# A change to a kernel

A Trainium2 kernel in raw Bass. Each change is traced through the code before it is run; then its result is given, and at the end why.

## The inputs

The reference program's inputs, by name, type and shape:

~~~text
L0_attn_x: float32 [2, 2048, 256]
L0_attn_Wq: float32 [256, 256]
L0_attn_bq: float32 [256]
L0_attn_Wk: float32 [256, 256]
L0_attn_bk: float32 [256]
L0_attn_Wv: float32 [256, 256]
L0_attn_bv: float32 [256]
L0_attn_Wo: float32 [256, 256]
L0_attn_bo: float32 [256]
L0_ffn_wqkv: float32 [2, 256, 1536]
L0_ffn_q_scale: float32 [2, 64]
L0_ffn_k_scale: float32 [2, 64]
L0_ffn_wo: float32 [2, 512, 256]
L0_ffn_ln_g: float32 [2, 256]
L0_ffn_ln_b: float32 [2, 256]
L0_ffn_w1: float32 [2, 256, 1364]
L0_ffn_b1: float32 [2, 1364]
L0_ffn_w2: float32 [2, 682, 256]
L0_ffn_b2: float32 [2, 256]
~~~

## The kernel

This version passes the check below. Parts that the changes do not touch are left out, as marked.

~~~python
from contextlib import ExitStack
import concourse.bass as bass
import numpy as np
from concourse import mybir
F32 = mybir.dt.float32
BF16 = mybir.dt.bfloat16
F32R = mybir.dt.float32r
ACT = mybir.ActivationFunctionType
ALU = mybir.AluOpType
AX = mybir.AxisListType
P = 128
B, T, C = 2, 2048, 256
NT = B * T // P
TB = T // P
H1, D1 = 16, 16
NH = B * H1
NC = C // P
EPS = 1e-5
def identities(nc, block, ident, made):
    @block.gpsimd
    def _(pool):
        nc.gpsimd.memset(ident[:], 0.0).then_inc(made, 1)
        pool.wait_ge(made, 1)
        nc.gpsimd.affine_select(out=ident[:], in_=ident[:], compare_op=ALU.not_equal, fill=1.0,
# ... lines 25 to 27 left out
SPLIT_ROWS = 3 * D1
# ... lines 29 to 35 left out
LEAD = 5
OPENING = TB + LEAD
AHEAD = OPENING * BLOCKS + 1
# ... lines 39 to 48 left out
class Stacks:
    def __init__(self, nc, ctx, qk_dram):
        sb = lambda n, s, d=F32: ctx.enter_context(nc.sbuf_tensor(n, s, d))
        sem = nc.alloc_semaphore
# ... lines 53 to 55 left out
        self.q_minus = sb("q_minus_first", [P, OPENING, P], F32R)
        self.minus_ones_made, self.q_minus_made = sem("minus_ones_made"), sem("q_minus_made")
        self.for_max_loaded, self.for_scores_loaded = ([sem(f"{name}_loaded{slot}") for slot in range(BODY)] for name in ("for_max", "for_scores"))
    def load(self, sp, n, row0, loaded):
        for stack, what, parts in ((self.q, 0, (0, 1, 0)), (self.k, 1, (0, 0, 1))):
            for i, part in enumerate(parts):
                sp.dma_start(stack[row0 + i * D1:row0 + (i + 1) * D1, n % BODY, :].bitcast(F32), self.qk_dram[what, part, n]).then_inc(loaded[n % BODY], 16)
class Division:
    def __init__(self, nc, ctx, stacks):
        sem = nc.alloc_semaphore
# ... lines 66 to 68 left out
        self.inverse = stacks.q_minus[:, 0:TB].rearrange("p t c -> p (t c)").bitcast(F32)
# ... lines 70 to 86 left out
def project_phase(nc, ins, x_sb, VO, qk_dram, ident, stacks, qkT_stored):
    with ExitStack() as ctx:
        sb = lambda n, s, d=F32: ctx.enter_context(nc.sbuf_tensor(n, s, d))
        ps = lambda n, s, d=F32: ctx.enter_context(nc.psum_tensor(n, s, d))
        sem = nc.alloc_semaphore
# ... lines 92 to 94 left out
        w_sb = VO[:, 0, 0:NC * 3 * C].rearrange("p (k n) -> p k n", k=NC)
        w_hi, w_lo = sb("wqkv1_hi", [P, NC, 3 * C], F32R), sb("wqkv1_lo", [P, NC, 3 * C], F32R)
        bias_sb = sb("bqkv1_sb", [P, 3 * C])
        bias_parts = sb("bqkv1_parts", [P, 3 * C], F32R)
# ... lines 99 to 107 left out
        xn = sb("xn0", [P, 4, C])
        xT_hi, xT_lo = sb("xT0_hi", [P, 2, C], F32R), sb("xT0_lo", [P, 2, C], F32R)
        qk = sb("qk0", [P, 2, 2 * C])
        qk_cos = sb("qk_cos", [P, 2, 2 * C])
        qk_sin = sb("qk_sin", [P, 2, 2 * C])
# ... lines 113 to 126 left out
        stored = qkT_stored
        LOW_ROW = 32
        CHUNKS = (slice(0, 1), slice(1, 4), slice(4, TB), slice(TB, NT))
        FIRST_OF_CHUNK = {chunk.start: c for c, chunk in enumerate(CHUNKS)}
        V1 = VO[:, 1:].rearrange("p c t -> p (c t)").rearrange("p (n t d) -> p n t d", t=TB, d=D1)
        x_tiles = ins["x"].rearrange("b (t p) c -> p b t c", p=P)
# ... lines 133 to 136 left out
        identities(nc, block, ident, ident_made)
        @block.sync
        def _(sp):
# ... lines 140 to 142 left out
            for g in range(NT // GROUP):
                b, tokens = g * GROUP // TB, slice(g * GROUP % TB * P, (g * GROUP % TB + GROUP) * P)
                sp.wait_ge(qkT_split, GROUP * (g + 1))
                for part, tile in enumerate((hiT, loT)):
                    for c in range(4):
                        heads = slice(b * H1 + c % 2 * (H1 // 2), b * H1 + (c % 2 + 1) * (H1 // 2))
                        rows = qk_dram[c // 2, part, heads].rearrange("h d t -> (h d) t")
                        sp.dma_start(rows[:, tokens], tile[:, g % 2, c].bitcast(F32)).then_inc(stored[g % 2], 16)
# ... lines 151 to 153 left out
                if g in (TB // GROUP, TB // GROUP + 1):
                    n = g - TB // GROUP
                    sp.wait_ge(stacks.minus_ones_made, n + 1)
                    stacks.load(sp, n, 0, stacks.for_scores_loaded)
                    stacks.load(sp, n, SECOND, stacks.for_max_loaded)
        @block.vector
        def _(dve):
            for t in steps:
# ... lines 162 to 170 left out
                if t == -1:
                    dve.wait_ge(w_rounded, 2)
                    nc.vector.tensor_tensor(w_lo[:], w_sb, w_hi[:], ALU.subtract)
                    rows = slice(LOW_ROW, LOW_ROW + 32)
                    nc.vector.tensor_tensor(bias_parts[rows], bias_sb[rows], bias_parts[rows], ALU.subtract).then_inc(w_split, 1)
                if exists(t + 1):
                    s = (t + 1) % 2
                    dve.wait_ge(xT_rounded, t + 2)
                    nc.vector.tensor_tensor(xT_lo[:, s], psT[:, s, 0:C], xT_hi[:, s], ALU.subtract).then_inc(xT_split, 1)
# ... lines 180 to 196 left out
                if exists(t - 2):
# ... lines 198 to 202 left out
                    nc.vector.tensor_tensor(loT[:, g % 2, :, at * P:(at + 1) * P], psR[:, v % 2].rearrange("p (c t) -> p c t", c=4),
                                            hiT[:, g % 2, :, at * P:(at + 1) * P], ALU.subtract).then_inc(qkT_split, 1)
        @block.gpsimd
        def _(pool):
# ... lines 207 to 214 left out
            for n in range(BODY):
                nc.gpsimd.memset(stacks.k[SECOND // 2:SECOND, n].bitcast(F32), -1.0).then_inc(stacks.minus_ones_made, 1)
                pool.wait_ge(stacks.minus_ones_made, n + 1)
            def negate(i):
                n, start, stop = Q_MINUS_PIECES[i]
                rows = slice(0, SPLIT_ROWS)
                pool.wait_ge(stacks.for_scores_loaded[n], 16 * LOADS)
                nc.gpsimd.tensor_scalar(stacks.q_minus[rows, n * TB + start:n * TB + stop], stacks.q[rows, n, start * P:stop * P].rearrange("p (t c) -> p t c", c=P).bitcast(F32),
                                        -1.0, None, ALU.mult).then_inc(stacks.q_minus_made, 1)
                pool.wait_ge(stacks.q_minus_made, i + 1)
# ... lines 225 to 244 left out
        def _(pe):
# ... lines 246 to 250 left out
            for t in steps:
                if exists(t + 1):
                    pe.wait_ge(xn_made, t + 2)
                    for k in range(NC):
                        last = nc.tensor.transpose(psT[:, (t + 1) % 2, k * P:(k + 1) * P], xn[:, (t + 1) % 4, k * P:(k + 1) * P], ident[:])
                    last.then_inc(xT_in_psum, 1)
                if exists(t):
# ... lines 258 to 264 left out
                    for out, columns, done in ((psQK[:, s], slice(0, 2 * C), None), (psV[:, s, 0:C], slice(2 * C, 3 * C), proj_done)):
# ... lines 266 to 271 left out
                if exists(t - 2):
# ... lines 273 to 278 left out
                    for c in range(4):
                        last = nc.tensor.transpose(psR[:, v % 2, c * P:(c + 1) * P], qk_rot[:, v % 2, c * P:(c + 1) * P], ident[:])
# ... lines 281 to 283 left out
        def _(act):
            act.dma_start(w_sb, ins["wqkv1"].rearrange("(k p) n -> p k n", p=P)).then_inc(weights_loaded, 16)
            act.dma_start(bias_sb[:], ins["bqkv1"].partition_broadcast(P)).then_inc(bias_loaded, 16)
            act.dma_start(cos_sb[:], ins["cos1"].rearrange("(t p) d -> p t d", p=P)).then_inc(cos_loaded, 16)
            act.dma_start(sin_sb[:], ins["sin1"].rearrange("(t p) (s d) -> p t s d", p=P, s=2)).then_inc(sin_loaded, 16)
            for t in steps:
                if exists(t + 1):
                    s = (t + 1) % 2
                    act.wait_ge(xT_in_psum, t + 2)
                    nc.scalar.copy(xT_hi[:, s], psT[:, s, 0:C]).then_inc(xT_rounded, 1)
# ... lines 294 to 302 left out
                if exists(t):
                    b, s = t // TB, t % 2
                    act.wait_ge(proj_done, t + 1)
                    if t >= 2:
                        act.wait_ge(sin_done, t - 1)
                    nc.scalar.copy(qk[:, s], psQK[:, s]).then_inc(qk_copied, 1)
                    nc.scalar.copy(V1[:, b * H1:(b + 1) * H1, t % TB, :], psV[:, s, 0:C].rearrange("p (h d) -> p h d", h=H1)).then_inc(v_copied, 1)
                if exists(t - 2):
                    v = t - 2
                    g, at = v // GROUP, v % GROUP
                    act.wait_ge(qkT_in_psum, v + 1)
                    if g >= 2 and at == 0:
                        act.wait_ge(stored[g % 2], 16 * STORES * (g // 2))
                    nc.scalar.copy(hiT[:, g % 2, :, at * P:(at + 1) * P], psR[:, v % 2].rearrange("p (c t) -> p c t", c=4)).then_inc(qkT_rounded, 1)
def make_mask(nc, pool, mask_sb):
    mask_made = nc.alloc_semaphore("mask_made")
    nc.gpsimd.memset(mask_sb[:], 0.0).then_inc(mask_made, 1)
    pool.wait_ge(mask_made, 1)
    for keys in (slice(0, P), slice(2 * P, 3 * P)):
        nc.gpsimd.affine_select(out=mask_sb[:, keys], in_=mask_sb[:, keys], compare_op=ALU.is_ge, fill=NO_KEY,
# ... lines 323 to 329 stand in the diff
        sem = nc.alloc_semaphore
        q_stack, k_stack, q_minus_first = stacks.q, stacks.k, stacks.q_minus
        pieces = sb("weight_pieces", [P, 3, PIECE])
        v_ones = sb("v_ones", [P, BODY, TB, VW])
        probs = sb("probs", [P, PROBS, 512])
        excess = probs[:, PROBS - BLOCKS:].rearrange("p (i k) c -> p i k c", i=2)
        raw_piece, piece_hi, piece_lo = pieces[:, 0], pieces[:, 1].bitcast(F32R), pieces[:, 2].bitcast(F32R)
        mx = sb("mx", [P, BODY, TB, 2])
        head_max = sb("head_max", [P, TB])
        m_parts = sb("m_parts", [P, P])
        m_rows = sb("m_rows", [2 * TB, P], F32R)
        o_stage = sb("o_stage", [P, 2, 512])
        scores = ps("scores", [P, BANKS1, 512])
        aux = ps("aux", [P, 2, 2, 512])
        pv = ps("pv", [P, 512])
        values = VO[:, 1:].rearrange("p c t -> p (c t)").rearrange("p (n t d) -> p n t d", t=TB, d=D1)
        outputs, inverse, outputs_moved = VO, division.inverse, division.outputs_moved
        consts_made = sem("consts_made")
        for_max_loaded, for_scores_loaded, q_minus_made = stacks.for_max_loaded, stacks.for_scores_loaded, stacks.q_minus_made
# ... lines 349 to 353 left out
        head_max_made, m_high_made, m_parts_made = sem("head_max_made"), sem("m_high_made"), sem("m_parts_made")
        rows_slot = SECOND, SECOND + SPLIT_ROWS
        max_rows = slice(*rows_slot)
        block = ctx.enter_context(nc.Block())
        MAXIMA = NH * TB * BLOCKS
        FIRST_ITEMS = 2 * OPENING
# ... lines 360 to 364 left out
        def count_units():
            unit = 0
            for t in range(OPENING):
# ... lines 368 to 385 left out
        def _(sp):
# ... lines 387 to 391 left out
            def move_outputs(n):
                c, place = n // CHUNK, n % CHUNK * D1
                sp.wait_ge(pv_copied, n + 1)
                for j in range(BLOCKS):
                    columns = slice(j * 512, (j + 1) * 512)
                    sp.dma_start(division.sums_dram[0, n:n + 1, columns], o_stage[VW * j + D1:VW * j + D1 + 1, n % 2]).then_inc(division.stored, 16)
                    sp.dma_start(outputs[place:place + D1, c, columns], o_stage[VW * j:VW * j + D1, n % 2]).then_inc(outputs_moved, 16)
            def prepare_weights(i):
                if 0 < i <= len(PIECES):
                    sp.wait_ge(weights.parts_split, i)
                    if i - 1 >= IN_PLACE:
                        width = weights.raw_piece(ins, i - 1).shape[-1]
                        for part, piece in enumerate((piece_hi, piece_lo)):
                            sp.dma_start(weights.stored_piece(i - 1, part), piece[:, 0:width].bitcast(F32)).then_inc(weights.parts_stored, 16)
                if i < len(PIECES):
                    source = weights.raw_piece(ins, i)
                    sp.dma_start(raw_piece[:, 0:source.shape[-1]], source).then_inc(weights.raw_loaded, 16)
            for parity in range(2):
                sp.wait_ge(qkT_stored[parity], 16 * STORES * (NT // GROUP // 2))
            load_rows(0)
            load_output_weights(sp)
            for n in range(NH):
                sp.wait_ge(head_begun, n + 1)
                if 1 < n + 1 < NH:
                    stacks.load(sp, n + 1, 0, for_scores_loaded)
                if n + 2 < NH:
                    stacks.load(sp, n + 2, SECOND, for_max_loaded)
                if n >= 2:
                    division.store_inverse(sp, n - 2)
# ... lines 421 to 424 left out
                if n >= 2:
                    division.spread_inverse(sp, n - 2)
                if n >= 1:
                    division.load_sums(sp, n - 1)
                    prepare_weights(n - 1)
                if n == TABLES_HEAD:
                    for p in range(2):
                        weights.load_tables(sp, ins, p)
                if n == TABLES_HEAD + 1:
                    weights.load_small(sp, ins)
            division.store_inverse(sp, NH - 2)
            move_outputs(NH - 1)
            division.spread_inverse(sp, NH - 2)
            division.load_sums(sp, NH - 1)
            sp.wait_ge(outputs_moved, 16 * BLOCKS * NH)
        @block.gpsimd
        def _(pool):
# ... lines 442 to 446 left out
            def maxima_and_values(n):
# ... lines 448 to 450 left out
                nc.gpsimd.tensor_tensor(out=m_parts[:, TB:2 * TB], in0=head_max[:], in1=m_parts[:, 0:TB], op=ALU.subtract).then_inc(m_parts_made, 1)
                nc.gpsimd.tensor_copy(v_ones[:, n % BODY, :, 0:D1], values[:, n]).then_inc(v_made, 1)
                pool.wait_ge(v_made, n + 1)
            def divide(c, j):
                columns = slice(j * 512, (j + 1) * 512)
                pool.wait_ge(division.inverse_loaded, 16 * CHUNK * (c + 1))
                pool.wait_ge(outputs_moved, 16 * BLOCKS * CHUNK * (c + 1))
                nc.gpsimd.tensor_tensor(out=outputs[:, c, columns], in0=outputs[:, c, columns], in1=inverse[:, columns], op=ALU.mult).then_inc(division.divided, 1)
            def split_piece(i):
                width = weights.raw_piece(ins, i).shape[-1]
                raw = raw_piece[:, 0:width]
                if i < IN_PLACE:
                    _, _, k, columns = PIECES[i]
                    hi, lo = weights.wqkv_hi[:, k, columns], weights.wqkv_lo[:, k, columns]
                else:
                    hi, lo = piece_hi[:, 0:width], piece_lo[:, 0:width]
                    if i > IN_PLACE:
                        pool.wait_ge(weights.parts_stored, 32 * (i - IN_PLACE))
                pool.wait_ge(weights.raw_loaded, 16 * (i + 1))
                nc.gpsimd.tensor_copy(hi, raw).then_inc(weights.part_high_made, 1)
                pool.wait_ge(weights.part_high_made, i + 1)
                nc.gpsimd.tensor_tensor(out=lo, in0=raw, in1=hi, op=ALU.subtract).then_inc(weights.parts_split, 1)
            for n in range(NH):
# ... lines 474 to 479 stand in the diff
                    pool.wait_ge(division.divided, BLOCKS * (n // CHUNK))
            make_mask(nc, pool, mask_sb)
        @block.tensor
        def _(pe):
            def score_for_max(t, keys, out):
                n, tile = divmod(t, TB)
                if (tile, keys) in ((0, 0), (0, 2)):
                    pe.wait_ge(for_max_loaded[n % BODY], 16 * LOADS * (n // BODY + 1))
                return nc.tensor.matmul(out, q_stack[max_rows, n % BODY, tile * P:(tile + 1) * P], k_stack[max_rows, n % BODY, keys * 512:(keys + 1) * 512],
                                        start=True, stop=True)
            def for_act(item):
                if item >= BANKS1:
                    pe.wait_ge(act_emptied, item - BANKS1 + 1)
                return scores[:, item % BANKS1]
            def for_dve(m):
                unit = unit_of[m]
                if m % 2 == 0 and unit >= 2:
                    pe.wait_ge(dve_emptied, unit - 1)
# ... lines 498 to 500 left out
            def maximum_rows(n):
                pe.wait_ge(m_parts_made, n + 1)
                pe.wait_ge(dve_emptied, rows_unit[n] - 1)
                nc.tensor.transpose(aux[:, rows_unit[n] % 2, 0, 0:P], m_parts[:], ident[:]).then_inc(dve_filled, 1)
# ... lines 505 to 513 left out
            def weigh(step, half):
# ... lines 515 to 520 left out
                columns = slice(half * HALF, (half + 1) * HALF)
# ... lines 522 to 526 left out
            def first_difference(t, k):
# ... lines 528 to 531 left out
                out, rows = for_act(2 * t + k), slice(0, SPLIT_ROWS)
                nc.tensor.matmul(out, q_stack[rows, n, tile * P:(tile + 1) * P], k_stack[rows, n, (2 + k) * 512:(3 + k) * 512], start=True, stop=False)
                for_dve(t * BLOCKS + k)
                nc.tensor.matmul(out, q_minus_first[rows, t], k_stack[rows, n, k * 512:(k + 1) * 512], start=False, stop=True).then_inc(act_filled, 1)
                nc.tensor.matmul(pv[:], q_stack[max_rows, n, tile * P:(tile + 1) * P], k_stack[max_rows, n, k * 512:(k + 1) * 512], start=True, stop=True)
            for t in range(OPENING):
# ... lines 538 to 558 left out
            pe.wait_ge(weights.parts_split, IN_PLACE)
            for _ in range(30):
                nc.tensor.matmul(aux[:, 0, 0], weights.wqkv_lo[:, 0, 0:P], weights.wqkv_lo[:, 0, 0:512], start=True, stop=True)
        @block.scalar
        def _(act):
# ... lines 564 to 568 left out
            def exponentiate(e):
# ... lines 570 to 572 left out
                if e == PROBS - BLOCKS:
                    act.wait_ge(dve_emptied, unit_of[(OPENING - 1) * BLOCKS] + 1)
                nc.scalar.activation(probs[:, e % PROBS], scores[:, item_of_exp(e) % BANKS1], ACT.Exp, scale=float(D1) ** -0.5).then_inc(act_emptied, 1)
            def copy_outputs(n):
                act.wait_ge(pv_done, TB * (n + 1))
                if n >= 2:
                    act.wait_ge(outputs_moved, 16 * BLOCKS * (n - 1))
                    act.wait_ge(division.stored, 16 * BLOCKS * (n - 1))
                nc.scalar.copy(o_stage[:, n % 2], pv[:]).then_inc(pv_copied, 1)
            for t in range(OPENING):
# ... lines 583 to 591 left out
        def _(dve):
# ... lines 593 to 612 left out
            dve.wait_ge(consts_made, 1)
            for t in range(OPENING):
                if t == FIRST_ROWS:
                    copy_rows(0)
                take_joined_maximum(t, 2 * t + 1)
                if t == TB:
                    larger_half(0)
            for step in range(STEPS):
                n, s = divmod(step, TB)
                for j in range(BLOCKS):
                    m = BLOCKS * step + j + AHEAD
                    if m < MAXIMA and m % 2 == 1:
                        take_maximum(m)
                    if (s, j) == (LARGER_STEP, 0) and n + 1 < NH:
                        larger_half(n + 1)
                    if rows_here(step, j):
                        copy_rows(n + 1)
                    if (s, j) == (4, 0) and n >= 2:
# ... lines 631 to 636 stand in the diff
INNER = H2 * D2
HID = 682
HW = HID // P
HR = P // 2
HC = HW + 1
assert HID % P <= HR
W1_CHUNKS = 2 * HW + 1
W1_COLUMNS = W1_CHUNKS * P
NO_KEY, NO_SCORE = 1e30, 3e38
PAIRS = ((0, 2), (1, 3), (4, 6), (5, 7))
PLACE = {h: (j, u) for j, pair in enumerate(PAIRS) for u, h in enumerate(pair)}
BANKS = 8
TILES = LAYERS * NT
PIECE = 512
PIECES = ([("wqkv2", l, k, slice(a, a + PIECE)) for l in range(LAYERS) for k in range(NC) for a in range(0, 3 * INNER, PIECE)]
          + [("w1", l, k, slice(a, min(a + PIECE, W1_COLUMNS))) for l in range(LAYERS) for k in range(NC) for a in range(0, W1_COLUMNS, PIECE)]
          + [("w2", l, None, slice(a, a + PIECE)) for l in range(LAYERS) for a in range(0, HC * C, PIECE)])
IN_PLACE = NC * 3 * INNER // PIECE
class Weights:
    def __init__(self, nc, ctx, stacks):
        sb = lambda n, s, d=F32: ctx.enter_context(nc.sbuf_tensor(n, s, d))
        sem = nc.alloc_semaphore
        self.nc = nc
        self.wqkv_parts = nc.dram_tensor("wqkv2_parts", (2, P, NC, 3 * INNER), F32).ap()
        self.w1_parts = nc.dram_tensor("w1_parts", (LAYERS, 2, P, NC, W1_COLUMNS), F32).ap()
        self.w2_parts = nc.dram_tensor("w2_parts", (LAYERS, 2, P, HC * C), F32).ap()
        self.wqkv_hi = sb("wqkv2_hi", [P, NC, 3 * INNER], F32R)
        self.wqkv_lo = sb("wqkv2_lo", [P, NC, 3 * INNER], F32R)
# ... lines 665 to 670 stand in the diff
        self.b1_dve = sb("b1_dve", [P, LAYERS, W1_CHUNKS])
        self.raw_loaded, self.part_high_made, self.parts_split, self.parts_stored = (sem(n) for n in ("raw_loaded", "part_high_made", "parts_split", "parts_stored"))
        self.b2_dram, self.b2_copied = nc.dram_tensor("b2_copy", (LAYERS, C), F32).ap(), sem("b2_copied")
        self.tables_loaded, self.small_loaded = [sem(f"tables2_loaded{i}") for i in range(2)], sem("small2_loaded")
        self.wqkv1_loaded, self.w1_loaded, self.wo_loaded, self.w2_loaded = (sem(n) for n in ("wqkv2_1_loaded", "w1_2_loaded", "wo2_loaded", "w2_loaded"))
    def place_wide(self, ctx, stacks):
        sb = lambda n, s, d=F32: ctx.enter_context(self.nc.sbuf_tensor(n, s, d))
        in_q = stacks.q[:].rearrange("p b t -> p (b t)")
        self.w1 = tuple(in_q[:, part * NC * W1_COLUMNS:(part + 1) * NC * W1_COLUMNS].rearrange("p (k n) -> p k n", k=NC) for part in range(2))
        self.wo = sb("wo2_sb", [P, INNER // P, C])
        self.w2 = tuple(sb(f"w2_{part}", [P, HC, C], F32R) for part in ("hi", "lo"))
    def raw_piece(self, ins, i):
        name, l, k, columns = PIECES[i]
        return ins[name][l][:, columns] if name == "w2" else ins[name][l].rearrange("(k p) n -> p k n", p=P)[:, k, columns]
    def stored_piece(self, i, part):
        name, l, k, columns = PIECES[i]
        if name == "w2":
            return self.w2_parts[l, part, :, columns]
        return self.wqkv_parts[part, :, k, columns] if name == "wqkv2" else self.w1_parts[l, part, :, k, columns]
# ... lines 690 to 695 stand in the diff
        eng.wait_ge(self.b2_copied, 16)
        eng.dma_start(self.b2, self.b2_dram.partition_broadcast(P)).then_inc(self.small_loaded, 16)
        for name, tile in (("ln_g", self.ln_g), ("ln_b", self.ln_b), ("b1", self.b1), ("b1", self.b1_dve)):
            eng.dma_start(tile[:], ins[name]).then_inc(self.small_loaded, 16)
    SMALL = 6 * 16
    def load_wo(self, eng, ins, l):
        eng.dma_start(self.wo[:], ins["wo2"][l].rearrange("(k p) n -> p k n", p=P)).then_inc(self.wo_loaded, 16)
    def load_w1(self, eng, l):
        for part in range(2):
            eng.dma_start(self.w1[part].bitcast(F32), self.w1_parts[l, part]).then_inc(self.w1_loaded, 16)
    def load_w2(self, eng, l):
        for part in range(2):
            eng.dma_start(self.w2[part][:].rearrange("p k n -> p (k n)").bitcast(F32), self.w2_parts[l, part]).then_inc(self.w2_loaded, 16)
    def load_first(self, eng, ins):
        self.load_wo(eng, ins, 0)
        eng.wait_ge(self.parts_stored, 32 * (len(PIECES) - IN_PLACE))
        self.load_w1(eng, 0)
        self.load_w2(eng, 0)
    def load_second_wqkv(self, eng):
        for part, place in enumerate((self.wqkv_hi, self.wqkv_lo)):
            eng.dma_start(place[:].bitcast(F32), self.wqkv_parts[part]).then_inc(self.wqkv1_loaded, 16)
def feed_forward_phase(nc, ins, weights, stacks, division, x_sb, outputs, spare, wo1_loaded, x1_dram, mask_sb, ident, out):
    with ExitStack() as ctx:
        sb = lambda n, s, d=F32: ctx.enter_context(nc.sbuf_tensor(n, s, d))
        sem = nc.alloc_semaphore
# ... lines 721 to 730 left out
        in_k = buffers_in(stacks.k[:].rearrange("p b t -> p (b t)"))
        wqkv_hi, wqkv_lo, (w1_hi, w1_lo), wo_sb, (w2_hi, w2_lo) = weights.wqkv_hi, weights.wqkv_lo, weights.w1, weights.wo, weights.w2
        qks_sb, cos_sb, sin_sb, b2_sb = weights.qk_scale, weights.tables[:, :, 0], weights.tables[:, :, 1], weights.b2
        lng_sb, lnb_sb, b1_sb, b1_dve = weights.ln_g, weights.ln_b, weights.b1, weights.b1_dve
        first_half, second_half = slice(0, T // 2), slice(T // 2, T)
# ... lines 736 to 742 left out
        tables_small = sb("tables_small3", [P, NC + 1, C])
# ... lines 744 to 756 left out
        wo1_sb, bo1_sb = spare[:, 0:NC], spare[:, NC]
        hn = spare[:, NC]
        y = spare[:, 0:NC].rearrange("p k (v t) -> p k v t", v=2)
        in_minus = buffers_in(stacks.q_minus[:].rearrange("p t c -> p (t c)"))
# ... lines 761 to 766 left out
        in_q = buffers_in(stacks.q[:].rearrange("p b t -> p (b t)")[:, 2 * NC * W1_COLUMNS:])
        x1_in = [space(2, C).bitcast(F32) for space in (in_q, in_k)]
        zeros = stacks.q_minus[0:1, OPENING - 1].bitcast(F32)
# ... lines 770 to 786 left out
        columns_made = sem("constant_columns_made")
# ... lines 788 to 795 left out
        joined = lambda k: slice(0 if outputs_exist(k) else 2, 4 if outputs_exist(k - 3) else 2)
# ... lines 797 to 807 left out
        current = lambda v: v % 4 // 2
        key_blocks = lambda v: (current(v),) if first(v) else (0, 1)
        block_slice = lambda v: slice(key_blocks(v)[0], key_blocks(v)[-1] + 1)
        x_pairs = x_sb[:].rearrange("p (b t) c -> p b t c", b=2)
        def finished_pair(t):
            v = t - 5
            return v // 2 if v % 2 == 0 and NT * (LAYERS - 1) <= v < TILES else None
        block = ctx.enter_context(nc.Block())
        @block.sync
        def _(sp):
            x1_pairs = x1_dram.rearrange("p (b t) c -> p b t c", b=2)
            out_pairs = out.rearrange("b (t p) c -> p b t c", p=P)
            def load_x1(f):
                if f >= 2:
                    sp.wait_ge(out_made, f - 1)
                sp.dma_start(x1_in[f % 2], x1_pairs[:, :, f]).then_inc(x1_loaded[f % 2], 16)
            def store(f):
                sp.wait_ge(out_made, f + 1)
                sp.dma_start(out_pairs[:, :, f], x_pairs[:, :, f]).then_inc(out_stored, 16)
            def shift(v):
                s = v % 4
                sp.wait_ge(x_mid_made, v + 1)
# ... lines 830 to 836 stand in the diff
            for k in range(PAIRS1):
                b, t = batch_of(k), first_of(k)
                sp.wait_ge(x1_made, k + 1)
                sp.dma_start(x1_pairs[:, b, t:t + 2], x_of(k)).then_inc(x1_stored[k % 3], 16)
            weights.load_first(sp, ins)
            for t in steps:
                if t % 2 == 1 and exists(t + 5):
                    p = (t + 5) // 2
                    sp.wait_ge(tables_made, 2 * (p - 1))
                    weights.load_tables(sp, ins, p)
                if t == 1:
                    for i in range(3):
                        sp.wait_ge(x1_stored[i], 16 * len(range(i, PAIRS1, 3)))
                    for f in range(2):
                        load_x1(f)
                p = finished_pair(t - 1)
                if p is not None:
                    f = p - NT // 2
                    store(f)
                    if f + 2 < NT // 2:
                        load_x1(f + 2)
                if exists(t + 1):
                    shift(t + 1)
            store(NT // 2 - 1)
            sp.wait_ge(out_stored, 16 * (NT // 2))
        @block.gpsimd
        def _(pool):
            nc.gpsimd.memset(minus_half, -0.5).then_inc(columns_made, 1)
            nc.gpsimd.memset(zero_col, 0.0).then_inc(columns_made, 1)
# ... lines 866 to 873 stand in the diff
                pool.wait_ge(weights.tables_loaded[p % 2], 32 * (p // 2 + 1))
                if p >= 2:
                    pool.wait_ge(cos_done, 4 * (p - 1))
                by_half = lambda a: a.rearrange("p a (s d) -> p a s d", s=2)
                for table, source, scales in ((cos_table, cos_sb, qks_sb), (sin_table, sin_sb, qks_swapped)):
                    nc.gpsimd.tensor_tensor(out=by_half(table[:, p % 2]), in0=source[:, p % 2].unsqueeze(2).to_broadcast([P, 2, 2, D2 // 2]),
                                            in1=by_half(scales[:, layer(2 * p)]), op=ALU.mult).then_inc(tables_made, 1)
            def normalise(v, j):
                pool.wait_ge(rsums_made, 4 * v + j + 1)
                p4 = probs[j][:, :, block_slice(v).start * P:block_slice(v).stop * P]
                nc.gpsimd.tensor_tensor(out=p4, in0=p4, in1=rsums[:, j].unsqueeze(2).to_broadcast([P, 2, P * len(key_blocks(v))]), op=ALU.mult).then_inc(normed_pool, 1)
            def inverse_deviation(v):
                pool.wait_ge(var_made, v + 1)
                nc.gpsimd.tensor_tensor(out=rstd, in0=var_eps, in1=minus_half[:, 0:1], op=ALU.pow).then_inc(rstd_made, 1)
            def add_b2(v):
                pool.wait_ge(x_mid_made, v + 1)
                nc.gpsimd.tensor_tensor(out=x_sb[:, place(v)], in0=x_mid[:, v % 4, 0:2].rearrange("p a c -> p (a c)"), in1=b2_sb[:, layer(v)], op=ALU.add).then_inc(x_b2_made, 1)
            def sines(v):
# ... lines 892 to 901 left out
            def inverse_norms(v):
                for i, heads in enumerate((slice(H2, 2 * H2), slice(0, H2))):
# ... lines 904 to 907 left out
            def split_y(v):
                p, here = v // 2, slice(v % 2 * P, (v % 2 + 1) * P)
# ... lines 910 to 914 left out
                nc.gpsimd.tensor_tensor(out=hT_lo[:, p % 2, :, here], in0=y[:, :, v % 2], in1=hT_hi[:, p % 2, :, here], op=ALU.subtract).then_inc(y_split, 1)
            def split_hidden(p):
                first_half, second_half = slice(0, HC // 2), slice(HC // 2, HC)
                pool.wait_ge(act_high_made, p + 1)
                nc.gpsimd.tensor_tensor(out=act_lo[:, first_half], in0=gate[:, first_half], in1=act_hi[:, first_half], op=ALU.subtract).then_inc(act_split, 1)
# ... lines 920 to 922 left out
                nc.gpsimd.tensor_tensor(out=act_lo[:, second_half], in0=gate[:, second_half], in1=act_hi[:, second_half], op=ALU.subtract).then_inc(act_split, 1)
# ... lines 924 to 932 left out
            def divide_last(j):
                c, columns = NH // CHUNK - 1, slice(j * 512, (j + 1) * 512)
                pool.wait_ge(division.inverse_loaded, 16 * NH)
                nc.gpsimd.tensor_tensor(out=outputs[:, c, columns], in0=outputs[:, c, columns], in1=division.inverse[:, columns], op=ALU.mult).then_inc(division.divided, 1)
# ... lines 937 to 988 left out
        def _(pe):
            pe.wait_ge(weights.parts_split, IN_PLACE)
            def transposed_x(v):
# ... lines 992 to 999 left out
                for k in range(NC):
                    last = nc.tensor.transpose(bank[XT_BANK][:, k * P:(k + 1) * P], x_sb[:, place(v), k * P:(k + 1) * P], ident[:])
                last.then_inc(xT_done, 1)
            def project(v):
                pe.wait_ge(xT_split, v + 1)
                if v == NT:
                    pe.wait_ge(weights.wqkv1_loaded, 32)
                hi, lo = wqkv_hi, wqkv_lo
                for a in KEYS_FIRST:
                    if v:
                        pe.wait_ge(max_made, 4 * (v - 1) + a + 1)
                    columns = slice(a * INNER, (a + 1) * INNER)
                    for k in range(NC):
                        tokens = slice(1 - k, 1 - k + P)
# ... lines 1014 to 1017 left out
            def scores(v):
# ... lines 1019 to 1023 left out
                for both in ((0, 1), (2, 3)):
# ... lines 1025 to 1038 left out
                    for u in range(2):
                        for j in both:
                            h = PAIRS[j][u]
                            rows = slice(h % 2 * D2, (h % 2 + 1) * D2)
                            at = 2 * u * P + blocks[0] * P
                            last = nc.tensor.matmul(bank[S_BANK[j]][:, at:at + n_keys].rearrange("p (b k) -> p b k", k=P), qT[rows, h // 2, :],
                                                    kT[rows, v % 2, blocks[0]:blocks[-1] + 1, h // 2, :], start=True, stop=True)
                            if u == 1:
                                last.then_inc(S_done, 1)
            def transposed_hidden_in(v):
# ... lines 1049 to 1055 left out
                for k in range(NC):
                    last = nc.tensor.transpose(bank[HT_BANK][:, k * P:(k + 1) * P], hn[:, k * P:(k + 1) * P], ident[:])
                last.then_inc(hT_done, 1)
            def transposed_probs(v):
                hidden_before = v % 2 == 0 and v >= 4
                for j in range(4):
# ... lines 1062 to 1076 left out
                    for u in range(2):
                        for kb in key_blocks(v):
                            last = nc.tensor.transpose(bank[PT_BANK[j]][:, (2 * u + kb) * P:(2 * u + kb + 1) * P], probs[j][:, u, kb * P:(kb + 1) * P], ident[:])
                    last.then_inc(PT_done, 1)
            def hidden(p, chunks):
                if p % (NT // 2) == 0 and 0 in chunks:
                    pe.wait_ge(weights.w1_loaded, 32 * (layer(2 * p) + 1))
# ... lines 1084 to 1120 left out
            def transposed_q_k(v):
                t = v - 2
                pe.wait_ge(rotary_done, v + 1)
                for a in range(2):
# ... lines 1125 to 1136 left out
                    for c in range(4):
                        last = nc.tensor.transpose(bank[qkT_bank(v)[a]][:, c * P:(c + 1) * P], qk_rot[:, a, c * P:(c + 1) * P], ident[:])
                    last.then_inc(qkT_done, 1)
            def attended(v):
                t = v - 1
                if v % NT == 0:
                    pe.wait_ge(weights.wo_loaded, 16 * (layer(v) + 1))
# ... lines 1144 to 1150 left out
                for c in range(4):
                    last = nc.tensor.matmul(bank[Y_BANK][:, 0:C], oT[:, c], wo_sb[:, c], start=(c == 0), stop=(c == 3))
                last.then_inc(Y_done, 1)
            def hidden_out(v):
                t = v + 3 - v % 2
                if v % NT == 0:
                    pe.wait_ge(weights.w2_loaded, 32 * (layer(v) + 1))
# ... lines 1158 to 1162 left out
                out, tokens = bank[F_BANK[v % 2]][:, 0:C], slice(v % 2 * P, (v % 2 + 1) * P)
# ... lines 1164 to 1167 left out
                    nc.tensor.matmul(out, act_hi[:, c, tokens], w2_lo[:, c], start=False, stop=False)
                def low_term(c):
                    if c % (HC // 2) == 0:
                        pe.wait_ge(act_split, 2 * (v // 2) + c // (HC // 2) + 1)
                    return nc.tensor.matmul(out, act_lo[:, c, tokens], w2_hi[:, c], start=False, stop=(c == HC - 1))
                for c in range(HC + LOW_BEHIND):
                    if c < HC:
                        high_terms(c)
                    if c >= LOW_BEHIND:
                        last = low_term(c - LOW_BEHIND)
                last.then_inc(F_done, 1)
            def outputs_of_first(k):
                b, out = batch_of(k), bank[O_BANK[k % 4]][:].rearrange("p (i c) -> p i c", i=2)
                if k == QUARTER:
                    pe.wait_ge(division.divided, BLOCKS * (NH // CHUNK - 1) + BLOCKS // 2)
                if k == 3 * QUARTER:
                    pe.wait_ge(division.divided, BLOCKS * (NH // CHUNK) - 1)
                    pe.wait_ge(division.divided_dve, 1)
                if k >= 4:
# ... lines 1187 to 1197 stand in the diff
                    transposed_x(0)
                if k == 8:
                    project(0)
                if k == 11:
                    transposed_x(1)
                if k == 14:
                    transposed_q_k(0)
            transposed_x(2)
            for t in steps:
                if exists(t + 1):
                    scores(t + 1)
                if t % 2 == 0 and exists(t - 2):
                    hidden((t - 2) // 2, (0, 1, 2))
                if t % 2 == 1 and exists(t - 3):
                    hidden_out(t - 3)
                if exists(t + 2):
                    project(t + 2)
                if exists(t + 1):
                    transposed_probs(t + 1)
# ... lines 1217 to 1233 left out
        def _(act):
            act.wait_ge(weights.small_loaded, weights.SMALL)
            act.wait_ge(columns_made, 3)
            def exponentials(v):
                keys = slice(block_slice(v).start * P, block_slice(v).stop * P)
# ... lines 1239 to 1291 left out
            def round_xT(v):
                act.wait_ge(xT_done, v + 1)
                nc.scalar.copy(xT_hi[:, v % 4, :, 1:], bank[XT_BANK][:, 0:C].rearrange("p (k t) -> p k t", k=NC))
                after = xT_hi[:, (v + 2) % 4, 1, 0:1]
                nc.scalar.copy(after, zero_col if first(v + 2) else bank[XT_BANK][:, C - 1:C]).then_inc(xT_rounded, 1)
# ... lines 1297 to 1303 left out
            def outputs_step(k):
# ... lines 1305 to 1309 left out
                if outputs_exist(k - 2):
                    if k >= 4:
                        act.wait_ge(x1_made, k - 3)
                    for i in range(2):
                        normalise_outputs(y_normed[:, k % 2, i], bank[O_BANK[(k - 2) % 4]][:, i * C:(i + 1) * C], k - 2, i, o_normed)
# ... lines 1315 to 1327 left out
            for t in steps:
                if exists(t + 1):
                    exponentials(t + 1)
                if t == NT - 1:
                    act.wait_ge(Y_done, NT)
                    weights.load_wo(act, ins, 1)
                if t == NT + 1:
                    weights.load_w1(act, 1)
                if t == NT + 2:
                    act.wait_ge(F_done, NT)
                    weights.load_w2(act, 1)
                if t == -1:
                    outputs_step(PAIRS1 + 1)
                if exists(t + 2):
# ... lines 1342 to 1345 left out
                    if t + 2 == NT - 1:
                        weights.load_second_wqkv(act)
# ... lines 1348 to 1365 left out
        def _(dve):
            dve.wait_ge(weights.small_loaded, weights.SMALL)
# ... lines 1368 to 1372 left out
            dve.wait_ge(columns_made, 2)
            for s in range(2):
                nc.vector.tensor_copy(xT_lo[:, s, 1, 0:1], zero_col)
            def mask_and_maximum(v, j):
# ... lines 1377 to 1382 left out
                for u, h in enumerate(PAIRS[j]):
                    last = nc.vector.tensor_tensor_reduce(out=probs[j][:, u, at:at + n_keys], in0=src[:, 2 * u * P + at:2 * u * P + at + n_keys],
                                                          in1=mask_sb[:, mask_at:mask_at + n_keys], scale=rnorm[:, v % 2, h:h + 1], scalar=NO_SCORE,
# ... lines 1386 to 1394 left out
            def split_xT(v):
                dve.wait_ge(xT_rounded, v + 1)
                nc.vector.tensor_tensor(xT_lo[:, v % 4, :, 1:], bank[XT_BANK][:, 0:C].rearrange("p (k t) -> p k t", k=NC), xT_hi[:, v % 4, :, 1:], ALU.subtract)
# ... lines 1398 to 1400 left out
                else:
                    last = nc.vector.tensor_tensor(xT_lo[:, s, 1, 0:1], bank[XT_BANK][:, C - 1:C], xT_hi[:, s, 1, 0:1], ALU.subtract)
                last.then_inc(xT_split, 1)
            def add_hidden(v):
                dve.wait_ge(F_done, v + 1)
                dve.wait_ge(x_b2_made, v + 1)
                nc.vector.tensor_tensor(x_sb[:, place(v)], bank[F_BANK[v % 2]][:, 0:C], x_sb[:, place(v)], ALU.add).then_inc(x_new, 1)
# ... lines 1408 to 1417 left out
            def normalise_mid(v):
# ... lines 1419 to 1421 left out
                nc.vector.tensor_scalar(hn[:].rearrange("p (a c) -> p a c", a=2), x_mid[:, v % 4, 0:3:2], mv[:, 0:1], rstd, ALU.subtract, ALU.mult).then_inc(hn_made, 1)
# ... lines 1423 to 1448 left out
            def gated(p, j):
                dve.wait_ge(gate_made, HC * p + j + 1)
                rows, column = (slice(0, P), j) if j < HW else (slice(0, HR), 2 * HW)
                nc.vector.scalar_tensor_tensor(gate[rows, j], bank[H_BANK[j]][rows, 0:2 * P], b1_dve[rows, layer(2 * p), column:column + 1],
                                               gate[rows, j], ALU.add, ALU.mult).then_inc(act_made, 1)
            def add_attended(v):
                dve.wait_ge(Y_done, v + 1)
                nc.vector.tensor_tensor(x_mid[:, v % 4, 0:2].rearrange("p a c -> p (a c)"), bank[Y_BANK][:, 0:C], x_sb[:, place(v)], ALU.add).then_inc(x_mid_made, 1)
# ... lines 1457 to 1469 left out
            def divide_last(j):
                c, columns = NH // CHUNK - 1, slice(j * 512, (j + 1) * 512)
                dve.wait_ge(division.inverse_loaded, 16 * NH)
                nc.vector.tensor_tensor(outputs[:, c, columns], outputs[:, c, columns], division.inverse[:, columns], ALU.mult).then_inc(division.divided_dve, 1)
# ... lines 1474 to 1476 left out
            def outputs_moments(k):
                s, here = k % 4, range(4)[joined(k)]
                if outputs_exist(k):
                    dve.wait_ge(o_done, k + 1)
                    for i in range(2):
                        last = nc.vector.bn_stats(ostats[:, s, i], bank[O_BANK[k % 4]][:, i * C:(i + 1) * C])
# ... lines 1483 to 1498 left out
            division.invert_sums(dve, NH - 1)
# ... lines 1500 to 1574 left out
                    add_attended(t + 1)
def program(nc, ins, out):
    with ExitStack() as ctx:
        hold = lambda c, n, s, d=F32: c.enter_context(nc.sbuf_tensor(n, s, d))
        x_sb = hold(ctx, "x_sb", [P, NT, C])
        ident = hold(ctx, "ident", [P, P])
        mask_sb = hold(ctx, "mask_sb", [P, 3 * P])
        x1_dram = nc.dram_tensor("x1_dram", (P, NT, C), F32).ap()
        qk_dram = nc.dram_tensor("qk_dram", (2, 2, NH, D1, T), F32).ap()
        spare = hold(ctx, "wo1_bo1_sb", [P, NC + 1, C])
        wo1_sb, bo1_sb = spare[:, 0:NC], spare[:, NC]
        wo1_loaded = nc.alloc_semaphore("wo1_loaded")
        def load_output_weights(sp):
            sp.dma_start(wo1_sb, ins["wo1"].rearrange("(k p) n -> p k n", p=P)).then_inc(wo1_loaded, 16)
            sp.dma_start(bo1_sb, ins["bo1"].partition_broadcast(P)).then_inc(wo1_loaded, 16)
        stacks = Stacks(nc, ctx, qk_dram)
        qkT_stored = [nc.alloc_semaphore(f"qkT_stored{g}") for g in range(2)]
        with ExitStack() as till_fed:
            VO = hold(till_fed, "VO", [P, 1 + NH * D1 // P, T])
# ... lines 1594 to 1600 stand in the diff
    import numpy as np
    import concourse.bacc as bacc
    from concourse.bass_utils import run_bass_kernel_spmd
    i = {k.replace("L0_", ""): np.asarray(v) for k, v in inputs.items()}
    f32 = np.float32
    pos = np.arange(T, dtype=f32)
    inv = (f32(1.0) / f32(10000.0) ** (np.arange(0, D1, 2, dtype=f32) / f32(D1))).astype(f32)
    fr = pos[:, None] * inv[None, :]
    half = np.arange(0, D2, 2, dtype=f32)
    inv2 = (f32(1.0) / f32(10000.0) ** (half / f32(D2))).astype(f32)
    fr2 = pos[:, None] * inv2[None, :]
    base = (half + f32(0.4 * D2)) / f32(1.4 * D2)
    power = (pos - f32(T // 2)) / f32(P // 2)
    scale = (base[None, :] ** power[:, None]).astype(f32)
    cos2, sin2 = np.cos(fr2), np.sin(fr2)
    qc, qs, kc, ks = cos2 * scale, sin2 * scale, cos2 / scale, sin2 / scale
    def chunked(w, axis):
        a, gate = np.split(w, 2, axis=axis)
        (a, a_rest), (gate, gate_rest) = (np.split(x, [HW * P], axis=axis) for x in (a, gate))
# ... lines 1620 to 1624 left out
    arrays = {
# ... lines 1626 to 1635 left out
        "w2": np.pad(i["ffn_w2"], ((0, 0), (0, HC * P - HID), (0, 0))).reshape(LAYERS, HC, P, C).transpose(0, 2, 1, 3).reshape(LAYERS, P, HC * C),
# ... lines 1637 to 1646 left out
    ins = {k: nc.dram_tensor("in_" + k, v.shape, mybir.dt.from_np(v.dtype), kind="ExternalInput").ap()
           for k, v in arrays.items()}
    out = nc.dram_tensor("out_0", (B, T, C), F32, kind="ExternalOutput").ap()
    program(nc, ins, out)
    r = run_bass_kernel_spmd(nc, [{"in_" + k: v for k, v in arrays.items()}], core_ids=[0])
    return r.results[0]["out_0"]
~~~

## The check

Each version is built for the chip and then run in the instruction-level simulator with its race detector on. The run must end, and the outputs must be finite and agree with the reference within bounds. A version can fail by a data race, a semaphore race, a deadlock, NaN or inf, wrong values, a read of memory that it has not written, or a refusal by the build. The simulator fills memory that was never written with NaN and refuses most reads of bytes that still belong to an earlier tile. The race detector takes semaphore waits and drains, with what follows from them, as order. Queue order serves between TensorE's matmuls and transposes, except in the row-tile case below; on another engine it does not order a compute instruction's write after an earlier compute instruction's read, whatever the distance. It also counts as data races, when nothing orders them, two engines on one PSUM bank and 32-partition quadrant, reads included; two matmuls from different row tiles of one tiling mode into one bank and quadrant; and two Pool instructions in which different Q7 cores both read or both write the same 16 partitions, the cores being counted from each operand's start partition. A wait on an engine's compute instruction covers its earlier compute instructions. Most reads of SBUF or PSUM bytes last written under another tensor's name are refused, padding included.

## Change 1, to the kernel above

~~~diff
--- before.py
+++ after.py
@@ -323,7 +323,7 @@
                                 base=0, pattern=[[1, P]], channel_multiplier=-1)
     nc.gpsimd.affine_select(out=mask_sb[:, P:2 * P], in_=mask_sb[:, P:2 * P], compare_op=ALU.is_ge, fill=NO_KEY,
                             base=0, pattern=[[-1, P]], channel_multiplier=1)
-def attention_phase(nc, ins, division, VO, mask_sb, weights, ident, load_output_weights, stacks, qkT_stored):
+def attention_phase(nc, ins, division, VO, mask_sb, weights, ident, load_output_weights, stacks, qkT_stored, bo1_sb, wo1_loaded):
     with ExitStack() as ctx:
         sb = lambda n, s, d=F32: ctx.enter_context(nc.sbuf_tensor(n, s, d))
         ps = lambda n, s, d=F32: ctx.enter_context(nc.psum_tensor(n, s, d))
@@ -474,6 +474,8 @@
                 maxima_and_values(n)
                 if 0 <= n - 2 < len(PIECES):
                     split_piece(n - 2)
+                if n == BO1_HEAD:
+                    weights.split_bo1(pool, bo1_sb, wo1_loaded)
                 if n % CHUNK == 2 and n > 2:
                     for j in range(BLOCKS):
                         divide(n // CHUNK - 1, j)
@@ -631,6 +633,7 @@
                         division.invert_sums(dve, n - 2)
             division.invert_sums(dve, NH - 2)
 LOW_BEHIND = 3
+BO1_HEAD = 5
 KEYS_FIRST = (1, 0, 2)
 LAYERS = 2
 H2, D2 = 8, 64
@@ -665,6 +668,8 @@
         self.tables = sb("tables2", [P, 2, 2, 2, D2 // 2])
         self.qk_scale = sb("qk_scale_sb", [P, LAYERS, 2, D2])
         self.b2 = stacks.q_minus[:, TB:TB + LAYERS * C // P].rearrange("p t c -> p (t c)").rearrange("p (l c) -> p l c", l=LAYERS).bitcast(F32)
+        self.bo1_parts, self.picks = sb("bo1_parts", [P, C], F32R), stacks.q_minus[:, OPENING - 1]
+        self.bo1_split = sem("bo1_split")
         self.ln_g = sb("ln_g_sb", [P, LAYERS, NC])
         self.ln_b = sb("ln_b_sb", [P, LAYERS, NC])
         self.b1 = sb("b1_sb", [P, LAYERS, W1_CHUNKS])
@@ -690,6 +695,20 @@
     def load_tables(self, eng, ins, p):
         for i, name in enumerate(("cos2", "sin2")):
             eng.dma_start(self.tables[:, p % 2, i], ins[name].rearrange("(t p) (a d) -> p t a d", p=P, a=2)[:, p % TB]).then_inc(self.tables_loaded[p % 2], 16)
+    def split_bo1(self, pool, bo1_sb, wo1_loaded):
+        parts, split = self.bo1_parts, self.bo1_split
+        high, low = slice(32, 33), slice(64, 65)
+        pool.wait_ge(wo1_loaded, 32)
+        self.nc.gpsimd.memset(parts[:].bitcast(F32), 0.0).then_inc(split, 1)
+        self.nc.gpsimd.memset(self.picks.bitcast(F32), 0.0).then_inc(split, 1)
+        pool.wait_ge(split, 2)
+        for rows in (high, low):
+            self.nc.gpsimd.memset(self.picks[rows].bitcast(F32), 1.0).then_inc(split, 1)
+            self.nc.gpsimd.tensor_copy(parts[rows], bo1_sb[rows]).then_inc(split, 1)
+        pool.wait_ge(split, 6)
+        self.nc.gpsimd.tensor_tensor(out=parts[low], in0=bo1_sb[low], in1=parts[low], op=ALU.subtract).then_inc(split, 1)
+        pool.wait_ge(split, self.SPLIT_BO1)
+    SPLIT_BO1 = 7
     def load_small(self, eng, ins):
         eng.dma_start(self.qk_scale[:], ins["qk_scale"].partition_broadcast(P)).then_inc(self.small_loaded, 16)
         eng.dma_start(self.b2_dram, ins["b2"]).then_inc(self.b2_copied, 16)
@@ -830,7 +849,7 @@
                 sp.dma_start(x_mid[1:P, s, 2], x_mid[0:P - 1, s, 1]).then_inc(shifted[v % 2], 16)
                 above = zeros if first(v) else x_mid[P - 1:P, (v - 2) % 4, 1]
                 if v < 2:
-                    sp.wait_ge(columns_made, 4)
+                    sp.wait_ge(columns_made, 3)
                 sp.dma_start(x_mid[0:1, s, 2], above).then_inc(shifted[v % 2], 16)
             division.store_inverse(sp, NH - 1)
             division.spread_inverse(sp, NH - 1)
@@ -866,8 +885,6 @@
             pool.wait_ge(columns_made, 2)
             nc.gpsimd.memset(gate[HR:P, HW], 0.0).then_inc(columns_made, 1)
             pool.wait_ge(columns_made, 3)
-            nc.gpsimd.memset(zeros, 0.0).then_inc(columns_made, 1)
-            pool.wait_ge(columns_made, 4)
             pool.wait_ge(weights.small_loaded, weights.SMALL)
             pool.wait_ge(scales_made, 2)
             def rotary_tables(p):
@@ -1187,11 +1204,12 @@
                     pe.wait_ge(o_normed, 2 * (k - 3))
                 for i in range(2):
                     tokens = slice((first_of(k) + i) * P, (first_of(k) + i + 1) * P)
-                    nc.tensor.matmul(out[:, i], ident[:], bo1_sb, start=True, stop=False)
+                    nc.tensor.matmul(out[:, i], weights.picks, weights.bo1_parts[:], start=True, stop=False)
                     for c in range(NC):
                         last = nc.tensor.matmul(out[:, i], outputs[:, b * NC + c, tokens], wo1_sb[:, c], start=False, stop=(c == NC - 1))
                 last.then_inc(o_done, 1)
             pe.wait_ge(wo1_loaded, 32)
+            pe.wait_ge(weights.bo1_split, weights.SPLIT_BO1)
             for k in range(PAIRS1):
                 outputs_of_first(k)
                 if k == 7:
@@ -1594,7 +1612,7 @@
             project_phase(nc, ins, x_sb, VO, qk_dram, ident, stacks, qkT_stored)
             weights = Weights(nc, till_fed, stacks)
             division = Division(nc, till_fed, stacks)
-            attention_phase(nc, ins, division, VO, mask_sb, weights, ident, load_output_weights, stacks, qkT_stored)
+            attention_phase(nc, ins, division, VO, mask_sb, weights, ident, load_output_weights, stacks, qkT_stored, bo1_sb, wo1_loaded)
             weights.place_wide(till_fed, stacks)
             feed_forward_phase(nc, ins, weights, stacks, division, x_sb, VO, spare, wo1_loaded, x1_dram, mask_sb, ident, out)
 def kernel(**inputs):
~~~

### Trace

1. Diff in order.
   - `attention_phase` gains `bo1_sb` and `wo1_loaded`.
   - The Pool head loop calls `split_bo1` when `n == BO1_HEAD`, which is 5.
   - `Weights` gains `bo1_parts` [P, 256] F32R, `picks = stacks.q_minus[:, OPENING - 1]` (slot 20, [P, 128]) and semaphore `bo1_split`.
   - `split_bo1` adds four memsets, two copies and one subtract.
   - SP waits `columns_made` for 3 instead of 4.
   - Pool loses the memset of `zeros` and its wait.
   - The bias matmul becomes `picks` by `bo1_parts`.
   - PE waits `bo1_split` for 7.
   - The call site passes the two new arguments.

2. Names. `BO1_HEAD` and `SPLIT_BO1` are read only when the functions run, after the module and class bodies are complete. `sem` and `self.nc` are set earlier in `__init__`. `bo1_sb` and `wo1_loaded` exist in `program` before the call. With NH = 32, head 5 occurs once, so the split runs once.

3. Slot map of `q_minus`. OPENING = 16 + 5 = 21. `inverse` covers slots 0 to 15. `b2` covers TB to TB + 512/128, which is 16 to 19. `picks` is slot 20, 512 bytes per partition, disjoint from both. `zeros` is row 0 of the same slot, under the same tensor name.

4. Could Pool overwrite slot 20 while PE still needs the negated q? `first_difference(t, k)` reads `q_minus_first[rows, t]` for t up to 20. Pool reaches the new call at head 5 after `maxima_and_values(5)` and `split_piece(3)`. The latter waits `raw_loaded` for 64; SP issues that fourth load from `prepare_weights(3)` at n = 4, behind `head_begun >= 5`. The head maxima also depend on PE: AHEAD is 85 for 4 blocks, and head 5's last maximum is number 5 * 64 + 63 = 383, produced near step 74, long after the 21 opening trips. DVE must wait on such a PE product before `larger_half(5)`, and Pool's `head_max` read depends on DVE. A wait on a PE instruction covers the opening matmuls. The exact wait lines are left out, but the dependence on data is visible. `negate` wrote the slot earlier on Pool itself and waits `q_minus_made` after each piece. No overlap follows.

5. Is the bias loaded? SP runs `load_output_weights(sp)` before its head loop, with two DMAs of 16 on `wo1_loaded`. Pool waits 32, the full total, so neither DMA can be mistaken for the other. That SP code waits on `qkT_stored` and on what `load_rows(0)` needs, not on head 5, so no cycle arises.

6. The `bo1_split` count. Two full memsets give 2, and Pool waits 2. The loop runs twice: rows 32 add two (4), rows 64 add two (6), and Pool waits 6. The subtract gives 7, and Pool waits 7. Every wait equals the total issued to that point, all on one engine. PE's wait of 7 is the final total.

7. Q7 cores. The full memsets put partition 32 on core 2 and partition 64 on core 4. The [1, N] operations starting at 32 and 64 all count from their start partition and use core 0. Could these cross unordered? The wait of 2 separates the full memsets from the row operations and also covers `split_piece`'s unwaited subtract. All four row operations use core 0. The wait of 6 covers the copy of `parts[low]` before the in-place subtract. On the far side, the wait of 7 stands before `maxima_and_values(6)`; the `divide` calls need n % 8 == 2, which 5 is not. The Trainium skill's GPSIMD page says consecutive Pool instructions are no barrier between cores, and these waits supply the order it asks for.

8. Values. `parts[32]` is bo1 rounded to F32R. `parts[64]` first holds the same rounded value, then bo1 minus it. All other rows of `parts` are 0. `picks` rows 32 and 64 are 1.0 over 128 columns, the rest 0. The product lhsT.T @ rhs gives, for each of 128 tokens, high + low = bo1 over 256 columns. The old form, identity by a broadcast bias, gave the same result. No row is unwritten, so no NaN times zero arises.

9. Legality. Both matmul operands are F32R, with K = 128, M = 128, N = 256 and fp32 output of 1 KiB within one bank. Memsets through `.bitcast(F32)` on F32R memory match the existing `stacks.k` memset of -1.0 that feeds F32R matmuls, and the copy and subtract have the operand types of `split_piece`. All Pool operands are SBUF, starting at partitions 0, 32 or 64.

10. PSUM group. `out[:, i]` starts with the new matmul, then two fp32 matmuls accumulate with `start=False`. Does an F32R first matmul cover a different region? It writes the same 128 partitions and 256 columns, so by the skill's PSUM page every written element has its bit set and the next two add. The start for i = 1 clears bits only after group 0 has finished.

11. The removed `zeros` memset. SP's `above = zeros` reads row 0 of slot 20. The bytes are now written by the `picks` memset; rows 32 and 64 alone turn to 1, so row 0 stays 0. SP waits `columns_made` for 3. Pool's three increments come after it had waited `bo1_split >= 7`, so that wait implies the memset landed. The remaining increments are minus_half, zero_col and gate, totalling 3, so 3 is reachable. ACT waits 3 and DVE waits 2, as before, and the removed Pool wait for 4 guarded only the removed memset.

12. Might a feed-forward buffer lie over slot 20 while PE reads `picks`? `in_minus` is laid over `q_minus`, and its size lines are left out. The passing kernel already kept row 0 of this slot intact from the start of the phase, for reads at layer starts, and full-partition buffers there would have destroyed it. No printed line writes it.

13. `bo1_sb` shares bytes with `hn`. DVE writes `hn` in the feed-forward phase. The Pool reads of bo1 completed before Pool's wait of 7, and PE's wait of 7 precedes the outputs on which `x1`, and then `hn`, depend. The early release adds no hazard.

14. Space. `bo1_parts` adds 1 KiB per partition for both later phases. Several sizes (PROBS, the feed-forward buffers) are left out, so the total cannot be formed; this remains a small unknown.

15. Weighing. No certain fault was met. The riskiest new access is Pool's full write of slot 20 against PE's opening reads, closed by the head-5 dependence, of which `pool.wait_ge(weights.raw_loaded, 16 * (i + 1))` is a printed link. Second is SP's read of `zeros`, closed by Pool's wait of 7 before the `columns_made` increments. The forecast is a pass, with doubt left for space and the unseen buffer lines.

Verdict before the run: it passes the check (chance of passing: 84 in 100).

### Result

The version passed the check. It also gave the right result on a Trainium2 chip.

## Why change 1 passed

A near version failed with a data race:

~~~text
RaceCondition: Serialization hazard (Pool instruction with Q7 core 0 reading SBUF partitions 64-79 then Pool instruction with Q7 core 4 reading SBUF partitions 64-79): the earlier instruction is Pool instruction #184 and engine Pool is only synchronized with Pool instructions through #183 when the current instruction issues; two Q7 cores both reading, or both writing, the same 16 SBUF partitions at the same time can corrupt data and hang the Pool engine (seen on trn2 hardware). Make the Pool engine wait for the earlier instruction's completion before it issues the current one.
Earlier instruction:
[cut]
~~~

From that version to this one:

~~~diff
--- before.py
+++ after.py
@@ -708,4 +708,5 @@
         pool.wait_ge(split, 6)
         self.nc.gpsimd.tensor_tensor(out=parts[low], in0=bo1_sb[low], in1=parts[low], op=ALU.subtract).then_inc(split, 1)
+        pool.wait_ge(split, self.SPLIT_BO1)
     SPLIT_BO1 = 7
     def load_small(self, eng, ins):
~~~

The weak place is the end of `split_bo1`. Its subtract reads `bo1_sb[low]` and `parts[low]`, with `low = slice(64, 65)`. The Q7 cores are counted from the operand's start, so core 0 serves this row. A Pool instruction over all partitions serves the same row with core 4. `pool.wait_ge(split, self.SPLIT_BO1)` makes Pool wait for the seventh increment, the subtract's own, before anything later issues.

The near version lacks only that line. Its message gives core 0 and then core 4, both reading partitions 64-79, with Pool synchronized through #183 while the earlier instruction is #184. Instruction #184 is the subtract: the wait of 6 covers everything before it, nothing covers the subtract itself, and the one added line, which waits for the subtract's increment, removed the fault. The later one is likely the first full-partition read in `maxima_and_values(6)`, whose opening lines are left out; the printed message cuts off the instructions. PE's wait for 7 gives Pool no order.

The deciding rule comes from the message and the check: two Q7 cores reading the same 16 partitions need a wait between the instructions. The GPSIMD page of the skill says only that consecutive Pool instructions are no barrier between cores, and warns of stale reads; it does not state the read-read rule. Inside the function, the waits of 2 and 6 separate the full memsets, the row operations and the subtract. The chip run also gave the right result.

The trace in hindsight. The forecast was right. Step 7 decided it: it counts the row operations from their start partition, puts them on core 0 against core 4 of a full-partition instruction, and sets the wait of 7 before `maxima_and_values(6)`. Recounted: 2 + 4 + 1 = 7 increments, slot 20 of 21, and maximum 383 at step 74. Step 4 rested partly on left-out lines for the maxima waits, step 12 inferred the extent of `in_minus`, and step 14 could not form the space total. The pass settles that the build found room, and that the checker found slot 20 ordered and unspoiled in that run. The chip run adds a right output, without proving the ordering for every schedule.

To carry over. When Pool work on a slice starting at partition 32 or 64 is placed between full-partition Pool instructions, count the Q7 cores from each operand's start and check for a Pool wait on completion on both sides, after the last slice instruction too, even when both sides only read.
